# A change to a kernel

A Trainium2 kernel in raw Bass for eight cores. Each change is traced through the code before it is run; then its result is given, and at the end why.

## The inputs

From the reference program:

~~~python
kernel_name = 'mk_conv_seq_d1_conv_nchw256_4ce75c'
_drawn_inputs = setup_inputs
def setup_inputs(seed: int = 0):
    np.random.seed(seed)
    _w = jnp.asarray
    def _rec_inputs():
        import jax
        import jax.numpy as jnp
        _gk = jax.random.key(seed)
        x = -0.0002928 + 1 * jax.random.normal(jax.random.fold_in(_gk, 1), (4, 256, 64, 64), jnp.float32)
        return x
    x = _rec_inputs()
    def _L0_conv_setup():
        import jax, jax.numpy as jnp
        import numpy as np
        EPS = 1e-05
        key = jax.random.key(seed)
        ks = jax.random.split(key, 6)
        B, C, H, W = (4, 256, 64, 64)
        Cr = C // 4
        return {'x': jax.random.normal(ks[0], (B, C, H, W), dtype=jnp.float32), 'gamma': jax.random.normal(ks[1], (1,), dtype=jnp.float32), 'w1': jax.random.normal(ks[2], (Cr, C), dtype=jnp.float32) * 0.05, 'b1': jax.random.normal(ks[3], (Cr,), dtype=jnp.float32) * 0.05, 'w2': jax.random.normal(ks[4], (C, Cr), dtype=jnp.float32) * 0.05, 'b2': jax.random.normal(ks[5], (C,), dtype=jnp.float32) * 0.05}
    _L0_conv_all = _L0_conv_setup()
    _L0_conv_in = {k: v for k, v in _L0_conv_all.items() if k in ('gamma', 'w1', 'b1', 'w2', 'b2', )}
    del _L0_conv_all
    return {
        "x": x,
        "L0_conv_gamma": _L0_conv_in["gamma"],
        "L0_conv_w1": _L0_conv_in["w1"],
        "L0_conv_b1": _L0_conv_in["b1"],
        "L0_conv_w2": _L0_conv_in["w2"],
        "L0_conv_b2": _L0_conv_in["b2"],
    }
def setup_inputs(seed=0):
    import zlib
    import numpy as np
    out = dict(_drawn_inputs(seed))
    spreads = {}
    factors = {'L0_conv_w1': 3.122}
    for name, (base, spread) in spreads.items():
        noise = np.random.default_rng([zlib.crc32(name.encode()), seed]).standard_normal(out[name].shape)
        drawn = base * np.exp(spread * noise) if base else spread * noise
        out[name] = jnp.asarray(drawn.astype(out[name].dtype))
    for name, factor in factors.items():
        out[name] = (out[name] * factor).astype(out[name].dtype)
    return out
~~~

## The kernel

This version passes the check below. Parts that the changes do not touch are left out, as marked.

~~~python
import math
from collections import namedtuple
from contextlib import ExitStack
import numpy as np
import concourse.bass as bass
from concourse import mybir
F32 = mybir.dt.float32
F16 = mybir.dt.float16
I32 = mybir.dt.int32
ALU = mybir.AluOpType
ACT = mybir.ActivationFunctionType
AX = mybir.AxisListType
CORES = 8
P = 128
BLK = 512
TPB = BLK // P
RING = 4
# ... lines 18 to 21 left out
EPS = 1e-5
# ... lines 23 to 28 left out
GROUP = 2
PAIR_TILES = 2
def block_order(NB):
    QB = NB // 2
    columns = [b for i in range(QB) for b in (i, QB + i)]
    return [columns[1], columns[0]] + columns[2:]
def tile_order(NB, NT, CH, slots):
    QB, QT = NB // 2, NT // 2
    tiles, accs = [], []
# ... lines 38 to 42 left out
    def add(kind, row, blk, t, pv=False, first=False, last=False, kept=(), taken=(), pair=None):
# ... lines 44 to 53 left out
    for g in range((NT - QT) // GROUP):
        for blk in columns if g else block_order(NB):
# ... lines 56 to 64 left out
            for c in inside:
                if c < g * GROUP:
# ... lines 67 to 72 left out
    for p in range(len(pairs) + 1):
        if p < len(pairs):
            i, j = pairs[p]
            for t in range(TPB):
                add("direct", i * TPB + t, j, t, True, t == 0, t == TPB - 1, pair=p)
            accs.append(j)
        if p >= 1:
            i, j = pairs[p - 1]
            for t in range(TPB):
                add("flip", j * TPB + t, i, t, True, t == 0, t == TPB - 1, pair=p - 1)
            accs.append(i)
    own0 = len(tiles)
    for i in range(QB):
        for t in range(TPB):
            add("direct", i * TPB + t, i, t, True, t == 0, t == TPB - 1)
        accs.append(i)
    return tiles, accs
def attention_gate_kernel(nc, xt, xq, gamma, w1t, b1, w2t, b2, out):
    NB, _, _, C = xt.shape
    N = NB * BLK
    NT = N // P
    QB, QT = NB // 2, NT // 2
    NQ = N // 2
    R = w1t.shape[1]
    CH = C // P
    assert CH == 2 and NB == 8 and GROUP == 2
    KEEP_SLOTS = 32
    KEEP_COLS = PAIR_TILES * P
    tiles, accs = tile_order(NB, NT, CH, KEEP_SLOTS)
    prepared = block_order(NB)
    place = {b: idx for idx, b in enumerate(prepared)}
    TILES = len(tiles)
    by_v = [tile for tile in tiles if tile.v is not None]
    others = [tile for tile in tiles if tile.o is not None]
    ends = {tile.k: tile for tile in by_v if tile.last}
    keeping = {tile.k: n for n, tile in enumerate(tile for tile in tiles if tile.kept)}
    OTHERS = len(others)
    PER_GROUP = GROUP * NB
# ... lines 111 to 115 left out
    BY_ACT = 3
# ... lines 117 to 120 left out
    for tile in by_v:
        if tile.v >= len(by_v) - Z_LATE:
            continue
        z_copy[tile.v] = tile.t % Z_COPIES
        z_prior[tile.v] = newest.get((tile.blk, z_copy[tile.v]))
        newest[tile.blk, z_copy[tile.v]] = tile.v
    def column(row):
        return place[row // TPB] * TPB + row % TPB
    with ExitStack() as ctx:
        def sb(name, shape, dt):
            return ctx.enter_context(nc.sbuf_tensor(name, shape, dt))
        def sem(name):
            return ctx.enter_context(nc.semaphore(name))
        xh = sb("xh", [P, NT, CH, P], F16)
        xl = sb("xl", [P, NT, CH, P], F16)
        xTh = sb("xTh", [P, NT, C], F16)
        xTl = sb("xTl", [P, NT, C], F16)
        store = sb("store", [P, EXP_SLOTS, BLK], F32)
        x_in = store[:, 0:NB * TPB * C // BLK, :].rearrange("p s n -> p (s n)").rearrange("p (i t c) -> p i t c", i=NB, t=TPB)
# ... lines 140 to 144 left out
        s_wide = weight[:, 0:QB * BLK // 2].bitcast(F16).rearrange("p (i t j) -> p i t j", i=QB, t=TPB)
        found = cacc[:].rearrange("p k n -> p (k n)").bitcast(F16).rearrange("p (t k j) -> p t k j", t=NT, k=CH)
        zsum = sb("zsum", [P, Z_COPIES, NQ], F32)
        shift = sb("shift", [P, NQ], F16)
        TURN_SLOTS = 3
        keep = sb("keep", [P, KEEP_SLOTS, KEEP_COLS], F32)
        xTn = keep[:, 0:TURN_SLOTS * TPB * C // KEEP_COLS, :].rearrange("p s n -> p (s n)").rearrange(
            "p (u t c) -> p u t c", u=TURN_SLOTS, t=TPB)
# ... lines 153 to 160 left out
        identh = sb("identh", [P, P], F16)
# ... lines 162 to 165 left out
        stats = sb("stats", [P, NT, 6], F32)
        mv = sb("mv", [P, NT, 2], F32)
        ve = sb("ve", [P, NT], F32)
        half = sb("half", [P, NT], F32)
        r0 = sb("r0", [P, NT], F32)
        r1 = sb("r1", [P, NT], F32)
        r2 = sb("r2", [P, NT], F32)
        r3 = sb("r3", [P, NT], F32)
        rs = sb("rs", [P, NT], F32)
        offset = sb("offset", [P, BY_ACT * TPB], F32)
        negm = sb("negm", [P, TPB], F32)
        d1 = sb("d1", [P, NT], F32)
        scol = sb("scol", [P, NT], F32)
        nbias = sb("nbias", [P, NT], F32)
        vmin = sb("vmin", [P, 1], F32)
        low = sb("low", [1, 1], F32)
        flag = sb("flag", [1, 1], I32)
        smax = sb("smax", [P, NB], F32)
        srow = sb("srow", [P, NT], F32)
        z_part = sb("z_part", [P, 2, GROUP, NB], F32)
        z_row = sb("z_row", [P, 2, GROUP], F32)
        rz_row = sb("rz_row", [P, 2, GROUP], F32)
# ... lines 188 to 190 left out
        w_pair = sb("w_pair", [P, NT, 2], F16)
# ... lines 192 to 209 left out
        ps = ctx.enter_context(nc.psum_tensor("ps", [P, 8, BLK], F32))
        ACC = RING
        SIDE = RING - 1
        SUM_BANK, MIN_BANK = 7, 6
        W_COL, H_COL, Z_COL = TPB, TPB + NT, TPB + NT + 1
        def side_bank(i):
            return SIDE if i < QB - 1 else 1
        def acc_bank(n):
            return ACC + CH * (n % 2)
        passed = sem("passed")
        x_ld = [sem(f"x_ld{i}") for i in range(NB)]
        par_in = sem("par_in")
        consts = sem("consts")
        par_done = sem("par_done")
        st_done = sem("st_done")
# ... lines 225 to 244 stand in the diff
        turned_ps = sem("turned_ps")
        wide_ps = sem("wide_ps")
        shift_across = [sem(f"shift_across{i}") for i in range(1, QB)]
        shift_done = sem("shift_done")
# ... lines 249 to 252 left out
        mx_s = sem("mx_s")
        mx_done = sem("mx_done")
        mx_chain = sem("mx_chain")
# ... lines 256 to 260 left out
        mx_free = sem("mx_free")
# ... lines 262 to 295 left out
        y_ld = [sem(f"y_ld{j}") for j in range(QB)]
        y_done = sem("y_done")
# ... lines 298 to 305 stand in the diff
            i = tile.o // GROUP + BY_ACT
# ... lines 307 to 314 stand in the diff
            return z_added[v % E_SLOTS], 16 * (v // E_SLOTS + 1)
        def wait_apart(eng, *waits):
            for s, value in waits:
                eng.wait_ge(s, value)
            eng.sem_inc(passed, 1)
        z_wide = e_ring[:, by_v[-1].v % E_SLOTS, :]
        def copies_by(tile):
            if tile.pair is not None:
                return len(keeping) + tile.pair * TPB + tile.t + 1
            return len(keeping) + PAIRS * TPB + tile.blk * (TPB - 1) + min(tile.t + 1, TPB - 1)
        def cols(blk):
            return slice(blk * BLK, (blk + 1) * BLK)
        def channels(x, k, row, n):
            return x[:, row:row + n, k, :]
        def wide(frm):
            return frm.rearrange("p (t j) -> p t j", j=P)
        @block.sync
        def _(sp):
            for i, b in enumerate(prepared):
                sp.dma_start(x_in[:, i], xt[b]).then_inc(x_ld[i], 16)
            sp.dma_start(w1T[:], w1t.rearrange("(k p) r -> p k r", p=P)).then_inc(par_in, 16)
            sp.dma_start(w2T[:], w2t).then_inc(par_in, 16)
            sp.dma_start(b1c[:], b1.rearrange("(r a) -> r a", a=1)).then_inc(par_in, 16)
# ... lines 338 to 348 stand in the diff
                                           s_wide[:, i - 1].rearrange("p t j -> p (t j)")).then_inc(shift_across[i - 2], 16)
                wait_apart(sp, (xTl_done, i + 1))
                sp.dma_start_transpose(xl[:, n:n + TPB].rearrange("p t k j -> p (t k) j"),
                                       xTl[:, n:n + TPB, :].rearrange("p t c -> p (t c)")).then_inc(xl_across[i - 2], 16)
            wait_apart(sp, (w_done, OTHERS))
            for j in range(QB):
                sp.dma_start(y[:, j], xq[j]).then_inc(y_ld[j], 16)
            for j in range(QB):
                for k in range(CH):
                    wait_apart(sp, (y_done, j * CH + k + 1))
                    sp.dma_start(out[j][:, k], y[:, j, k]).then_inc(y_out, 16)
            sp.wait_ge(y_out, 16 * CH * QB)
        @block.gpsimd
        def _(pool):
# ... lines 363 to 366 left out
            nc.gpsimd.memset(zones[:], float(2.0 ** -Z_DOWN)).then_inc(consts, 1)
            nc.gpsimd.memset(zones16[:], float(2.0 ** -Z_DOWN)).then_inc(consts, 1)
# ... lines 369 to 400 stand in the diff
                wait_apart(pool, (e_done, v + 1), prior)
# ... lines 402 to 430 stand in the diff
                                                scale=rs[:, n:n + 1])
                last.then_inc(norm_act, 1)
# ... lines 433 to 445 stand in the diff
                act.wait_ge(xs_ps, 1)
# ... lines 447 to 466 stand in the diff
                pair, slot = tile.kept[0]
                n = len(tile.kept)
# ... lines 469 to 472 left out
                nc.scalar.copy(to, frm).then_inc(copy_done, 1)
            def row_exps(tile):
                g = tile.o // PER_GROUP
                act.wait_ge(s_ready, tile.k + 1)
                if tile.v is not None:
# ... lines 478 to 480 left out
                elif tile.o < PER_GROUP:
                    act.wait_ge(*normalised(tile.o // 2))
                if g >= 2 and tile.o % PER_GROUP == 0:
                    act.wait_ge(zrow_done, g - 1)
                n = column(tile.row)
                nc.scalar.activation(store[:, tile.o % EXP_SLOTS, :], ps[:, tile.bank, :], ACT.Exp,
                                     bias=nbias[:, n:n + 1], scale=float(2.0 ** (-2 * XS)),
                                     accum_out=z_part[:, g % 2, tile.t, tile.blk:tile.blk + 1]).then_inc(row_exp, 1)
            def keep_scores(tile):
                act.wait_ge(s_ready, tile.k + 1)
                act.wait_ge(sub_done, tile.v + 1)
                if tile.pair is not None:
                    nc.scalar.copy(s_mem[:, tile.pair % 2, tile.t, :], ps[:, tile.bank, :]).then_inc(copy_done, 1)
                elif tile.t < TPB - 1:
                    later = slice((tile.t + 1) * P, BLK)
                    nc.scalar.copy(s_mem[:, tile.blk % 2, tile.t, later], ps[:, tile.bank, later]).then_inc(copy_done, 1)
# ... lines 497 to 504 left out
                nc.scalar.activation(e_ring[:, v % E_SLOTS, :], t_ring[:, v % EXPONENTS, :], ACT.Exp).then_inc(e_done, 1)
            def high_weight(j):
# ... lines 507 to 515 stand in the diff
                    exps(tile.v)
                if tile.kind == "other":
                    row_exps(tile)
# ... lines 519 to 525 stand in the diff
                if 0 <= tile.k - (OWN0 - 2 * NB) < NB:
                    high_weight(tile.k - (OWN0 - 2 * NB))
                if tile.k == OWN0 + 2:
                    act.wait_ge(wcol_ps, 1)
                    nc.scalar.copy(w_pair[:, :, 0], ps[:, SIDE, W_COL:W_COL + NT]).then_inc(wh_done, 1)
            act.wait_ge(zb_done, QB)
            act.wait_ge(el_done, by_v[-1].v + 1)
            nc.scalar.copy(z_wide, ps[:, side_bank(QB - 1), :]).then_inc(zw_done, 1)
# ... lines 534 to 541 left out
        def _(dve):
            count = [0]
            def chained(ins):
# ... lines 545 to 552 left out
            def variances(i):
                dve.wait_ge(st_done, i + 1)
# ... lines 555 to 564 stand in the diff
                dve.wait_ge(ve_done, n + 1)
                chained(nc.vector.tensor_tensor(r1[:, s], r0[:, s], r0[:, s], ALU.mult))
                chained(nc.vector.tensor_tensor(r2[:, s], r1[:, s], ve[:, s], ALU.mult))
                chained(nc.vector.tensor_scalar(r3[:, s], r2[:, s], -0.5 * 2 ** XS, 1.5 * 2 ** XS, ALU.mult, ALU.add))
                chained(nc.vector.tensor_tensor(rs[:, s], r3[:, s], r0[:, s], ALU.mult))
            def tokens(to, i):
                for t in range(TPB):
                    n = i * TPB + t
                    last = nc.vector.tensor_scalar(to[:, t, :], x_in[:, i, t, :], mv[:, n, 0:1], rs[:, n:n + 1],
# ... lines 574 to 602 stand in the diff
            chained(nc.vector.reciprocal(d1[:], ve[:]))
            nc.vector.tensor_scalar(nbias[:], d1[:], C * EPS, ES * math.log(2.0) - C, ALU.mult, ALU.add)
            nc.vector.tensor_scalar(scol[:], d1[:], -C * EPS, C - ES * math.log(2.0), ALU.mult, ALU.add)
            dve.wait_ge(vminT, 1)
            nc.vector.tensor_reduce(low[:], ps[0:1, MIN_BANK, 0:P], AX.X, ALU.min).then_inc(fchain, 1)
            dve.wait_ge(fchain, 1)
            nc.vector.tensor_scalar(flag[:], low[:], VAR_SAFE, None, ALU.is_lt).then_inc(flag_done, 1)
            wait_apart(dve, (flag_done, 1))
            search = dve.alloc_register("search_dve")
# ... lines 612 to 624 stand in the diff
                        dve.wait_ge(mx_turn, i)
                        dve.wait_ge(mx_xh, i)
                    tokens(searched, i).then_inc(mx_norm, 1)
# ... lines 628 to 653 stand in the diff
                nc.vector.tensor_copy(s_wide[:, i], scol[:, n:n + TPB].unsqueeze(2).broadcast_to([P, TPB, P])
                                      ).then_inc(wide_done, 1)
            def sub(tile):
                dve.wait_ge(s_ready, tile.k + 1)
                if tile.o is not None and tile.o < PER_GROUP and tile.t == 0:
                    dve.wait_ge(*((shift_across[tile.blk - 1], 16) if tile.blk else (shift_done, 1)))
                if tile.v >= EXPONENTS:
                    dve.wait_ge(e_done, tile.v - EXPONENTS + 1)
                nc.vector.scalar_tensor_tensor(t_ring[:, tile.v % EXPONENTS, :], ps[:, tile.bank, :], float(2.0 ** (-2 * XS)),
                                               shift[:, cols(tile.blk)], ALU.mult, ALU.subtract).then_inc(sub_done, 1)
            def low_part(v):
# ... lines 665 to 667 left out
                nc.vector.tensor_tensor(el_ring[:, v % RING, :], e_ring[:, v % E_SLOTS, :], eh_ring[:, v % RING, :],
                                        ALU.subtract).then_inc(el_done, 1)
            def add_context(tile):
                n, bank = tile.acc, acc_bank(tile.acc)
                dve.wait_ge(pv_done, tile.v + 1)
                to = cacc[:, :, cols(tile.blk)]
                if n < QB:
                    nc.vector.tensor_copy(to, ps[:, bank:bank + CH, :]).then_inc(acc_done, 1)
                else:
                    dve.wait_ge(acc_done, n)
                    nc.vector.tensor_tensor(to, to, ps[:, bank:bank + CH, :], ALU.add).then_inc(acc_done, 1)
            def row_sums(g):
                dve.wait_ge(row_exp, (g + 1) * PER_GROUP)
                nc.vector.tensor_reduce(z_row[:, g % 2, :], z_part[:, g % 2], AX.X, ALU.add).then_inc(zrow_done, 1)
# ... lines 682 to 684 left out
            def add_weight(tile):
                g = tile.o // PER_GROUP
                to = weight[:, cols(tile.blk)]
# ... lines 688 to 690 left out
                if g == 0 and tile.t == 0:
                    nc.vector.tensor_scalar(to, frm, rz_row[:, 0, 0:1], None, ALU.mult).then_inc(w_done, 1)
                else:
                    nc.vector.scalar_tensor_tensor(to, frm, rz_row[:, g % 2, tile.t:tile.t + 1], to, ALU.mult, ALU.add
                                                   ).then_inc(w_done, 1)
            def whole_sums(i):
                for s in range(Z_COPIES):
                    dve.wait_ge(*added(newest[i, s]))
                nc.vector.tensor_tensor(zsum[:, 0, cols(i)], zsum[:, 0, cols(i)], zsum[:, 1, cols(i)], ALU.add
                                        ).then_inc(zt_done, 1)
            def own_sums(i):
# ... lines 702 to 704 left out
                nc.vector.tensor_scalar(rz_pair[:, 0, :], rz[:], float(2.0 ** (ZS - Z_DOWN)), None, ALU.mult).then_inc(rchain, 1)
                dve.wait_ge(rchain, 3 * i + 2)
                nc.vector.scalar_tensor_tensor(rz_pair[:, 1, :], rz[:], float(2.0 ** (ZS - Z_DOWN)), rz_pair[:, 0, :],
                                               ALU.mult, ALU.subtract).then_inc(rchain, 1)
# ... lines 709 to 714 left out
            def normalise_context(i):
# ... lines 716 to 723 left out
                for k in range(CH):
                    to = cacc[:, k, cols(i)]
                    nc.vector.scalar_tensor_tensor(to, to, float(2.0 ** -(XS + ZS)), by, ALU.mult, ALU.mult,
                                                   accum_out=csum[:, k, i:i + 1]).then_inc(cn_done, 1)
            def last_context():
                dve.wait_ge(pv_done, by_v[-1].v + 1)
                for k in range(CH):
                    nc.vector.scalar_tensor_tensor(t_ring[:, k, :], ps[:, acc_bank(len(accs) - 1) + k, :], float(2.0 ** -(XS + ZS)),
                                                   z_wide, ALU.mult, ALU.mult,
                                                   accum_out=csum[:, k, QB:QB + 1]).then_inc(cn_done, 1)
            def low_weight(j):
# ... lines 735 to 743 stand in the diff
                if tile is not None and tile.v is not None:
                    sub(tile)
# ... lines 746 to 750 left out
                if waiting is not None:
                    low_part(waiting)
                waiting = tile.v if tile is not None else None
# ... lines 754 to 766 stand in the diff
                if w % PER_GROUP == 0 and 1 <= w // PER_GROUP <= GROUPS:
                    row_sums(w // PER_GROUP - 1)
                if 0 <= k - 1 - (OWN0 - 2 * NB) < NB:
                    low_weight(k - 1 - (OWN0 - 2 * NB))
                if k == OWN0 + 3:
                    dve.wait_ge(wh_done, 1)
                    nc.vector.tensor_tensor(w_pair[:, :, 1], ps[:, SIDE, W_COL:W_COL + NT], w_pair[:, :, 0], ALU.subtract
                                            ).then_inc(wp_done, 1)
                if k == OWN0 + TPB + CH:
                    dve.wait_ge(o_ps, 1)
                    nc.vector.tensor_reduce(osum[:], ps[:, SIDE, 0:2 * CH].rearrange("p (k a) -> p k a", k=CH),
                                            AX.X, ALU.add).then_inc(gchain, 1)
# ... lines 779 to 781 left out
                    nc.vector.scalar_tensor_tensor(base[:], osum[:], float(2.0 ** -XS), xsum[:], ALU.mult, ALU.add
# ... lines 783 to 791 left out
            nc.vector.tensor_reduce(ctot[:], csum[:, :, 0:QB], AX.X, ALU.add).then_inc(gchain, 1)
            dve.wait_ge(gchain, 3)
            nc.vector.tensor_tensor(pool_in[:], ctot[:], base[:], ALU.add).then_inc(pin_done, 1)
            last_context()
            dve.wait_ge(cn_done, (QB + 1) * CH)
            to = cacc[:, :, cols(QB - 1)]
            nc.vector.tensor_tensor(to, to, t_ring[:], ALU.add).then_inc(cn_last, 1)
            dve.wait_ge(ez_done, CH)
            nc.vector.tensor_scalar(ez1[:], ez[:], 1.0, None, ALU.add).then_inc(gchain, 1)
# ... lines 801 to 804 left out
            nc.vector.tensor_scalar(gcw[:], cw[:], gam[:], None, ALU.mult).then_inc(gchain, 1)
            dve.wait_ge(gchain, 6)
            for j in range(QB):
# ... lines 808 to 810 left out
                for k in range(CH):
                    nc.vector.scalar_tensor_tensor(y[:, j, k, :], cacc[:, k, cols(j)], gcw[:, k:k + 1], y[:, j, k, :],
                                                   ALU.mult, ALU.add).then_inc(y_done, 1)
        @block.tensor
        def _(pe):
            def sums_x(i):
                pe.wait_ge(x_ld[i], 16)
                for t in range(0, TPB, CH):
                    last = nc.tensor.matmul(ps[0:1, SUM_BANK, :], ones[:], x_in[:, i, t:t + CH, :].rearrange("p t c -> p (t c)"),
                                            start=(i == 0 and t == 0), stop=(i == NB - 1 and t == TPB - CH))
# ... lines 821 to 829 stand in the diff
                before = tile.before
                if before is None:
# ... lines 832 to 835 left out
                    pe.wait_ge(copy_done, keeping[before.k] + 1)
                if before.kind == "direct":
# ... lines 838 to 866 stand in the diff
                    kept = [keep[:, unit, :] for _, unit in tile.taken]
                    copies = sum(1 for at in keeping if at < tile.k - tile.o % PER_GROUP)
                else:
                    kept = [s_mem[:, tile.blk % 2, u, :] for u in range(tile.t if tile.pair is None else 0)]
                    copies = copies_by(tile) - (tile.t < TPB - 1)
                new = len(kept) * P
                if new < BLK:
                    for k in range(CH):
                        for a, c in ((xh, xh), (xh, xl), (xl, xh)):
                            last = nc.tensor.matmul(wide(ps[:, slot, new:]), a[:, tile.row, k, :],
                                                    channels(c, k, tile.blk * TPB + len(kept), TPB - len(kept)),
                                                    start=(k == 0 and a is xh and c is xh), stop=(k == CH - 1 and a is xl))
                if kept:
                    pe.wait_ge(copy_done, copies)
                for i, scored in enumerate(kept):
                    last = nc.tensor.transpose(ps[:, slot, i * P:(i + 1) * P], scored[:, tile.t * P:(tile.t + 1) * P], identf[:])
                last.then_inc(s_ready, 1)
# ... lines 884 to 890 left out
            def context(tile):
                bank = acc_bank(tile.acc)
                pe.wait_ge(el_done, tile.v + 1)
# ... lines 894 to 905 stand in the diff
                                                start=(tile.first and a is xTh and c is eh_ring),
                                                stop=(tile.last and c is el_ring))
                last.then_inc(pv_done, 1)
            def gather_sums(i):
# ... lines 910 to 919 left out
                for t in range(TPB):
                    last = nc.tensor.matmul(ps[:, side_bank(i), t:t + 1], zsum[:, 0, i * BLK + t * P:i * BLK + (t + 1) * P],
                                            zones[:], start=True, stop=(i < QB - 1))
                    if i == QB - 1:
                        for late in by_v[-Z_LATE:]:
                            for e in (eh_ring, el_ring):
                                last = nc.tensor.matmul(ps[:, side_bank(i), t:t + 1], e[:, late.v % RING, t * P:(t + 1) * P],
                                                        zones16[:], start=False, stop=(late is by_v[-1] and e is el_ring))
                last.then_inc(zs_done, 1)
            def spread_sums(i):
                pe.wait_ge(rz_done, i + 1)
                for t in range(TPB):
                    for a in range(2):
                        last = nc.tensor.matmul(ps[:, side_bank(i), t * P:(t + 1) * P], rz_wide[:, a, t, :], identh[:],
                                                start=(a == 0), stop=(a == 1))
                last.then_inc(zb_done, 1)
            def weight_columns():
                pe.wait_ge(wl_cast, NB)
                pe.wait_ge(sub_done, tiles[OWN0 - 1].v + 1)
                for t in range(NT):
                    for w in (wh, wl):
                        last = nc.tensor.matmul(ps[:, SIDE, W_COL + t:W_COL + t + 1], w[:, t * P:(t + 1) * P], ones16[:],
                                                start=(w is wh), stop=(w is wl))
                last.then_inc(wcol_ps, 1)
            def other_sums(k, part):
                pe.wait_ge(wp_done, 1)
                o = 2 * k
                for t in range(part * QT, (part + 1) * QT):
                    nc.tensor.matmul(ps[:, SIDE, o:o + 2], xTh[:, t, k * P:(k + 1) * P], w_pair[:, t, :],
                                     start=(t == 0), stop=False)
                    nc.tensor.matmul(ps[:, SIDE, o:o + 1], xTl[:, t, k * P:(k + 1) * P], w_pair[:, t, 0:1],
                                     start=False, stop=(t == NT - 1))
            def token_sums():
                for k in range(CH):
                    for t in range(CH):
                        last = nc.tensor.matmul(ps[:, SIDE, 2 * CH + k:2 * CH + k + 1], x_row[0:1, t, k * P:(k + 1) * P],
                                                ones[0:1, :], start=(t == 0), stop=(t == CH - 1))
# ... lines 957 to 980 stand in the diff
                    for k in range(CH):
                        for t in range(TPB):
                            last = nc.tensor.transpose(ps[:, ACC + k, t * P:(t + 1) * P], searched[:, t, k * P:(k + 1) * P],
                                                       identf[:])
                    last.then_inc(mx_turn, 1)
                with pe.Fori(0, NT) as r:
                    for u in range(QB):
                        pe.wait_ge(mx_free, 1)
                        pe.sem_inc(mx_free, -1)
                        for j in range(2):
                            for k in range(CH):
# ... lines 992 to 1001 stand in the diff
                    if tiles[k].kind == "flip":
                        flipped(tiles[k])
                    else:
                        scores(tiles[k])
# ... lines 1006 to 1010 left out
                done = tiles[k - LAG] if k >= LAG else None
                if done is not None and done.v is not None:
# ... lines 1013 to 1039 left out
def kernel(x, L0_conv_gamma, L0_conv_w1, L0_conv_b1, L0_conv_w2, L0_conv_b2):
# ... lines 1041 to 1043 left out
    B, C, H, W = x.shape
    N = H * W
    NB, QB, CH = N // BLK, N // BLK // 2, C // P
# ... lines 1047 to 1054 left out
    for core in range(CORES):
        b, h = divmod(core, CORES // B)
        tokens = np.roll(x[b].reshape(C, N), -h * (N // 2), axis=1)
        xt = np.ascontiguousarray(tokens.reshape(C, NB, TPB, P).transpose(1, 3, 2, 0))
# ... lines 1059 to 1069 left out
~~~

## The check

Each version is built for the chip and then run in the instruction-level simulator with its race detector on. The run must end, and the outputs must be finite and agree with the reference within bounds. A version can fail by a data race, a semaphore race, a deadlock, NaN or inf, wrong values, a read of memory that it has not written, or a refusal by the build. The simulator fills memory that was never written with NaN and refuses most reads of bytes that still belong to an earlier tile.

## Change 1, to the kernel above

~~~diff
--- before.py
+++ after.py
@@ -225,20 +225,17 @@
         ag_done = sem("ag_done")
         ve_done = sem("ve_done")
         pow_done = sem("pow_done")
-        rs_done = sem("rs_done")
         rs_pool = sem("rs_pool")
         pchain = sem("pchain")
         norm_act = sem("norm_act")
         norm_done = sem("norm_done")
-        xTh_act = sem("xTh_act")
-        xTh_pool = sem("xTh_pool")
+        xTh_done = sem("xTh_done")
         xTl_done = sem("xTl_done")
         xs_ps = sem("xs_ps")
         xsum_done = sem("xsum_done")
         xrow_done = sem("xrow_done")
-        xh_done = sem("xh_done")
         xl_done = sem("xl_done")
-        xh_across = [sem(f"xh_across{i}") for i in range(2, NB)]
+        xh_across = [sem(f"xh_across{i}") for i in range(NB)]
         xl_across = [sem(f"xl_across{i}") for i in range(2, NB)]
         dchain = sem("dchain")
         wide_done = sem("wide_done")
@@ -298,8 +295,8 @@
         cn_last = sem("cn_last")
         y_out = sem("y_out")
         block = ctx.enter_context(nc.Block())
-        CHUNKS = [0, 1, 2, 4, 6, 8]
-        ACT_CASTS = BY_ACT + 1
+        CHUNKS = [0, 1, 2, 3, 5, 8]
+        POOL_ROOTS = 3
         def prepares(tile):
             if tile.o is None or tile.o >= PER_GROUP or tile.t != GROUP - 1:
                 return 0
@@ -307,8 +304,6 @@
             return i if BY_ACT < i < NB else 0
         def normalised(i):
             return (norm_act, i + 1) if i < BY_ACT else (norm_done, i - BY_ACT + 1)
-        def cast(i):
-            return (xTh_act, i + 1) if i < ACT_CASTS else (xTh_pool, i - ACT_CASTS + 1)
         def chunk(n):
             return slice(CHUNKS[n] * TPB, CHUNKS[n + 1] * TPB)
         def added(v):
@@ -338,11 +333,13 @@
             with nc.allow_non_contiguous_dma(reason="a few hundred bytes"):
                 sp.dma_start(b2c[:], b2.rearrange("(k p) -> p k", p=P)).then_inc(par_in, 16)
             sp.dma_start(gam[:], gamma.rearrange("(a g) -> a g", a=1).broadcast_to([P, 1])).then_inc(par_in, 16)
-            for i in range(2, NB):
+            for i in range(NB):
                 n = prepared[i] * TPB
-                wait_apart(sp, cast(i))
+                wait_apart(sp, (xTh_done, i + 1))
                 sp.dma_start_transpose(xh[:, n:n + TPB].rearrange("p t k j -> p (t k) j"),
-                                       xTh[:, n:n + TPB, :].rearrange("p t c -> p (t c)")).then_inc(xh_across[i - 2], 16)
+                                       xTh[:, n:n + TPB, :].rearrange("p t c -> p (t c)")).then_inc(xh_across[i], 16)
+                if i < 2:
+                    continue
                 if i - 1 < QB:
                     wait_apart(sp, (wide_done, i))
                     sp.dma_start_transpose(shift[:, cols(i - 1)].rearrange("p (t j) -> p t j", t=TPB),
@@ -369,32 +366,35 @@
             pool.wait_ge(consts, 6)
             nc.gpsimd.affine_select(out=identf[:], in_=identf[:], compare_op=ALU.not_equal, fill=1.0, base=0,
                                     pattern=[[-1, P]], channel_multiplier=1).then_inc(consts, 1)
+            def guarded(n):
+                pool.wait_ge(ag_done, CHUNKS[n + 1])
+                s = chunk(n)
+                nc.gpsimd.tensor_scalar(ve[:, s], mv[:, s, 1], EPS, None, ALU.add).then_inc(ve_done, 1)
             def power(n):
                 pool.wait_ge(ve_done, n + 1)
                 s = chunk(n)
                 nc.gpsimd.tensor_tensor(r0[:, s], ve[:, s], half[:, s], ALU.pow).then_inc(pow_done, 1)
             def roots(n):
-                s, one = chunk(n), slice(CHUNKS[n] * TPB, (CHUNKS[n] + 1) * TPB)
+                s, first = chunk(n), 5 * n
+                if n:
+                    pool.wait_ge(rs_pool, n)
                 pool.wait_ge(pow_done, n + 1)
                 nc.gpsimd.tensor_tensor(r1[:, s], r0[:, s], r0[:, s], ALU.mult).then_inc(pchain, 1)
-                nc.gpsimd.tensor_scalar(negm[:], mv[:, one, 0], -1.0, None, ALU.mult).then_inc(pchain, 1)
-                pool.wait_ge(pchain, 1)
+                nc.gpsimd.tensor_scalar(negm[:], mv[:, s, 0], -1.0, None, ALU.mult).then_inc(pchain, 1)
+                pool.wait_ge(pchain, first + 1)
                 nc.gpsimd.tensor_tensor(r2[:, s], r1[:, s], ve[:, s], ALU.mult).then_inc(pchain, 1)
-                pool.wait_ge(pchain, 3)
+                pool.wait_ge(pchain, first + 3)
                 nc.gpsimd.tensor_scalar(r3[:, s], r2[:, s], -0.5 * 2 ** XS, 1.5 * 2 ** XS, ALU.mult, ALU.add).then_inc(pchain, 1)
-                pool.wait_ge(pchain, 4)
+                pool.wait_ge(pchain, first + 4)
                 nc.gpsimd.tensor_tensor(rs[:, s], r3[:, s], r0[:, s], ALU.mult).then_inc(pchain, 1)
-                pool.wait_ge(pchain, 5)
-                nc.gpsimd.tensor_tensor(offset[:, one], negm[:], rs[:, one], ALU.mult).then_inc(rs_pool, 1)
-            def high_transposed(i):
-                wait_apart(pool, normalised(i))
-                n = prepared[i] * TPB
-                nc.gpsimd.tensor_copy(xTh[:, n:n + TPB, :], xTn[:, i % TURN_SLOTS]).then_inc(xTh_pool, 1)
-            def low_transposed(i):
-                wait_apart(pool, cast(i))
-                n = prepared[i] * TPB
-                nc.gpsimd.tensor_tensor(xTl[:, n:n + TPB, :], xTn[:, i % TURN_SLOTS], xTh[:, n:n + TPB, :], ALU.subtract
-                                        ).then_inc(xTl_done, 1)
+                pool.wait_ge(pchain, first + 5)
+                nc.gpsimd.tensor_tensor(offset[:, s], negm[:], rs[:, s], ALU.mult).then_inc(rs_pool, 1)
+            def low_transposed(i, tiles=range(TPB)):
+                wait_apart(pool, (xTh_done, i + 1))
+                for t in tiles:
+                    n = prepared[i] * TPB + t
+                    nc.gpsimd.tensor_tensor(xTl[:, n, :], xTn[:, i % TURN_SLOTS, t, :], xTh[:, n, :], ALU.subtract
+                                            ).then_inc(xTl_done, 1)
             def add_sums(tile):
                 v = tile.v
                 prior = (z_zero, 1) if z_prior[v] is None else added(z_prior[v])
@@ -402,29 +402,26 @@
                 nc.gpsimd.dma_start(zsum[:, z_copy[v], cols(tile.blk)], e_ring[:, v % E_SLOTS, :], accum_op=ALU.add
                                     ).then_inc(z_added[v % E_SLOTS], 16)
             nc.gpsimd.memset(zsum[:], 0.0).then_inc(z_zero, 1)
-            power(0)
-            power(1)
+            for n in range(POOL_ROOTS):
+                guarded(n)
+                power(n)
+                roots(n)
             low_transposed(0)
-            power(2)
-            roots(2)
-            low_transposed(1)
+            guarded(3)
             power(3)
-            low_transposed(2)
+            low_transposed(1, range(0, 2))
+            guarded(4)
+            low_transposed(1, range(2, TPB))
             power(4)
-            low_transposed(3)
             for tile in tiles:
                 if tile.v in z_copy:
                     add_sums(tile)
-                if prepares(tile):
-                    if prepares(tile) >= ACT_CASTS:
-                        high_transposed(prepares(tile))
-                    low_transposed(prepares(tile))
         @block.scalar
         def _(act):
             act.wait_ge(consts, 7)
             nc.scalar.copy(identh[:], identf[:]).then_inc(par_done, 1)
             def normalise(i):
-                act.wait_ge(*((rs_done, i + 1) if i < 2 else (rs_pool, 1)))
+                act.wait_ge(rs_pool, i + 1)
                 for t in range(TPB):
                     n = i * TPB + t
                     last = nc.scalar.activation(xTn[:, i, t, :], x_in[:, i, t, :], ACT.Identity, bias=offset[:, n:n + 1],
@@ -433,13 +430,9 @@
             def high_transposed(i):
                 act.wait_ge(*normalised(i))
                 n = prepared[i] * TPB
-                nc.scalar.copy(xTh[:, n:n + TPB, :], xTn[:, i % TURN_SLOTS]).then_inc(xTh_act, 1)
-            def high(i):
-                act.wait_ge(turned_ps, 2 * i + 1)
-                for k in range(CH):
-                    nc.scalar.copy(channels(xh, k, prepared[i] * TPB, TPB), wide(ps[:, ACC + k, :])).then_inc(xh_done, 1)
+                nc.scalar.copy(xTh[:, n:n + TPB, :], xTn[:, i % TURN_SLOTS]).then_inc(xTh_done, 1)
             def low(i):
-                act.wait_ge(turned_ps, 2 * i + 2)
+                act.wait_ge(turned_ps, i + 1)
                 for k in range(CH):
                     nc.scalar.copy(channels(xl, k, prepared[i] * TPB, TPB), wide(ps[:, ACC + k, :])).then_inc(xl_done, 1)
             def row_of_x():
@@ -447,20 +440,20 @@
                 nc.scalar.copy(x_row[:], ps[0:1, SUM_BANK, :].rearrange("p (t c) -> p t c", t=CH)).then_inc(xrow_done, 1)
             normalise(0)
             high_transposed(0)
-            high(0)
             normalise(1)
             high_transposed(1)
+            normalise(2)
             low(0)
-            high(1)
-            normalise(2)
             high_transposed(2)
-            low(1)
             act.wait_ge(par_in, 16 * 5)
             nc.scalar.mul(nb2[:], b2c[:], -1.0).then_inc(par_done, 1)
+            low(1)
+            act.wait_ge(wide_ps, 1)
+            nc.scalar.copy(shift[:, cols(0)], ps[:, MIN_BANK, :]).then_inc(shift_done, 1)
             act.wait_ge(shifts_final, 1)
             def keep_rows(tile):
                 if tile.o == PER_GROUP:
-                    act.wait_ge(xTl_done, NB)
+                    act.wait_ge(xTl_done, TPB * NB)
                 if not tile.kept:
                     return
                 act.wait_ge(s_ready, tile.k + 1)
@@ -507,9 +500,6 @@
                 act.wait_ge(w_done, OTHERS)
                 nc.scalar.copy(wh[:, cols(j)], weight[:, cols(j)]).then_inc(wh_cast, 1)
             for tile in tiles:
-                if tile.k == 1:
-                    act.wait_ge(wide_ps, 1)
-                    nc.scalar.copy(shift[:, cols(0)], ps[:, ACC, :]).then_inc(shift_done, 1)
                 if tile.kind == "direct":
                     keep_scores(tile)
                 if tile.v is not None:
@@ -519,7 +509,7 @@
                     keep_rows(tile)
                     if tile.o == 1:
                         high_transposed(BY_ACT)
-                    if BY_ACT < prepares(tile) < ACT_CASTS:
+                    if prepares(tile):
                         high_transposed(prepares(tile))
                     if tile.o == PER_GROUP // 2 - 1:
                         row_of_x()
@@ -555,10 +545,6 @@
                 for t in range(i * TPB, (i + 1) * TPB):
                     last = nc.vector.bn_aggr(mv[:, t, :], stats[:, t, :])
                 last.then_inc(ag_done, 1)
-            def guarded(n):
-                dve.wait_ge(ag_done, CHUNKS[n + 1])
-                s = chunk(n)
-                nc.vector.tensor_scalar(ve[:, s], mv[:, s, 1], EPS, None, ALU.add).then_inc(ve_done, 1)
             def inverse_roots(n, chained):
                 s = chunk(n)
                 dve.wait_ge(pow_done, n + 1)
@@ -574,29 +560,17 @@
                                                    ALU.subtract, ALU.mult)
                 return last
             def normalise(i):
-                dve.wait_ge(xTl_done, i - TURN_SLOTS + 1)
+                dve.wait_ge(xTl_done, TPB * (i - TURN_SLOTS + 1))
                 tokens(xTn[:, i % TURN_SLOTS], i).then_inc(norm_done, 1)
+            def low_transposed(i):
+                wait_apart(dve, (xTh_done, i + 1))
+                n = prepared[i] * TPB
+                nc.vector.tensor_tensor(xTl[:, n:n + TPB, :], xTn[:, i % TURN_SLOTS], xTh[:, n:n + TPB, :], ALU.subtract
+                                        ).then_inc(xTl_done, TPB)
             dve.wait_ge(consts, 7)
-            def scales(n):
-                inverse_roots(n, chained)
-                s = chunk(n)
-                nc.vector.scalar_tensor_tensor(offset[:, s], mv[:, s, 0], -1.0, rs[:, s], ALU.mult, ALU.mult
-                                               ).then_inc(rs_done, 1)
             for i in range(NB):
                 statistics(i)
-                if i < 2:
-                    variances(i)
-                    guarded(i)
-                    if i == 0:
-                        scales(0)
-                    continue
-                if i == 2:
-                    scales(1)
-                    continue
-                if i % 2:
-                    variances(i - 1)
-                    variances(i)
-                    guarded((i + 1) // 2)
+                variances(i)
             dve.wait_ge(ag_done, NB)
             nc.vector.tensor_reduce(vmin[:], mv[:, :, 1], AX.X, ALU.min).then_inc(vmin_done, 1)
             dve.wait_ge(ve_done, len(CHUNKS) - 1)
@@ -612,13 +586,13 @@
             dve.reg_load(search, flag[0:1, 0:1])
             with dve.If_ne(search, 0):
                 dve.wait_ge(dchain, count[0])
-                dve.wait_ge(rs_pool, 1)
+                dve.wait_ge(rs_pool, POOL_ROOTS)
                 again = [0]
                 def chained_here(ins):
                     again[0] += 1
                     ins.then_inc(mx_roots, 1)
                     dve.wait_ge(mx_roots, again[0])
-                for n in range(3, len(CHUNKS) - 1):
+                for n in range(POOL_ROOTS, len(CHUNKS) - 1):
                     inverse_roots(n, chained_here)
                 for i in range(NB):
                     if i:
@@ -628,26 +602,27 @@
                     dve.wait_ge(mx_norm, i + 1)
                     dve.sem_inc(mx_tokens, 1)
                     dve.wait_ge(mx_turn, i + 1)
-                    n = prepared[i] * TPB
-                    nc.vector.tensor_copy(found[:, n:n + TPB], ps[:, ACC:ACC + CH, :].rearrange("p k (t j) -> p t k j", j=P)
+                    nc.vector.tensor_copy(found[:, i * TPB:(i + 1) * TPB], ps[:, ACC:ACC + CH, :].rearrange("p k (t j) -> p t k j", j=P)
                                           ).then_inc(mx_xh, 1)
                 dve.wait_ge(mx_xh, NB)
                 dve.sem_inc(mx_free, 1)
-                for r in range(NT):
-                    n = column(r)
+                with dve.Fori(0, NT) as r:
                     for u in range(QB):
-                        dve.wait_ge(mx_s, QB * r + u + 1)
+                        dve.wait_ge(mx_s, 1)
+                        dve.sem_inc(mx_s, -1)
                         nc.vector.tensor_reduce(smax[:, u * 2:(u + 1) * 2], ps[:, ACC:ACC + 2, :], AX.X, ALU.max
                                                 ).then_inc(mx_done, 1)
-                        dve.wait_ge(mx_done, QB * r + u + 1)
+                        dve.wait_ge(mx_done, 1)
+                        dve.sem_inc(mx_done, -1)
                         dve.sem_inc(mx_free, 1)
-                    nc.vector.tensor_reduce(srow[:, n:n + 1], smax[:], AX.X, ALU.max).then_inc(mx_chain, 1)
-                    dve.wait_ge(mx_chain, r + 1)
+                    nc.vector.tensor_reduce(srow[:, bass.ds(r, 1)], smax[:], AX.X, ALU.max).then_inc(mx_chain, 1)
+                    dve.wait_ge(mx_chain, 1)
+                    dve.sem_inc(mx_chain, -1)
                 nc.vector.tensor_scalar(nbias[:], srow[:], -2.0 ** (-2 * XS), ES * math.log(2.0), ALU.mult, ALU.add
                                         ).then_inc(mx_chain, 1)
                 nc.vector.tensor_scalar(scol[:], srow[:], 2.0 ** (-2 * XS), -ES * math.log(2.0), ALU.mult, ALU.add
                                         ).then_inc(mx_chain, 1)
-                dve.wait_ge(mx_chain, NT + 2)
+                dve.wait_ge(mx_chain, 2)
             dve.sem_inc(shifts_final, 1)
             def widen(i):
                 n = place[i] * TPB
@@ -735,9 +710,11 @@
                 dve.wait_ge(wh_cast, j + 1)
                 nc.vector.tensor_tensor(wl[:, cols(j)], weight[:, cols(j)], wh[:, cols(j)], ALU.subtract).then_inc(wl_cast, 1)
             widen(0)
-            dve.wait_ge(rs_pool, 1)
+            widen(1)
+            wait_apart(dve, (xTl_done, TPB * 2))
+            low_transposed(2)
+            inverse_roots(POOL_ROOTS, chained)
             normalise(BY_ACT)
-            widen(1)
             waiting = None
             for k in range(TILES + LAG + 2):
                 tile = tiles[k] if k < TILES else None
@@ -754,13 +731,14 @@
                 if k - LAG - 1 in ends and ends[k - LAG - 1] is not by_v[-1]:
                     add_context(ends[k - LAG - 1])
                 if k == GROUP:
-                    inverse_roots(3, chained)
                     widen(2)
                 if k == 2 * GROUP:
-                    inverse_roots(4, chained)
+                    inverse_roots(POOL_ROOTS + 1, chained)
                     widen(3)
                 if tile is not None and prepares(tile):
                     normalise(prepares(tile))
+                if tile is not None and tile.o is not None and tile.t == GROUP - 1 and BY_ACT < tile.o // GROUP + BY_ACT <= NB:
+                    low_transposed(tile.o // GROUP + BY_ACT - 1)
                 w = k - PAIR0 + OTHERS if tile is None or tile.o is None else tile.o
                 if 0 <= w - W_LAG < OTHERS:
                     add_weight(others[w - W_LAG])
@@ -821,9 +799,8 @@
                 return last
             def turned_shifts():
                 pe.wait_ge(wide_done, 1)
-                pe.wait_ge(xl_done, CH * 2)
                 for t in range(TPB):
-                    last = nc.tensor.matmul(ps[:, ACC, t * P:(t + 1) * P], s_wide[:, 0, t, :], identh[:],
+                    last = nc.tensor.matmul(ps[:, MIN_BANK, t * P:(t + 1) * P], s_wide[:, 0, t, :], identh[:],
                                             start=True, stop=True)
                 last.then_inc(wide_ps, 1)
             def free_bank(tile):
@@ -838,29 +815,22 @@
                     pe.wait_ge(copy_done, copies_by(before))
                 if before.v is not None:
                     pe.wait_ge(sub_done, before.v + 1)
-            def turned(x, i):
+            def turned_low(i):
+                pe.wait_ge(xTl_done, TPB * (i + 1))
+                if i:
+                    pe.wait_ge(xl_done, CH * i)
                 for k in range(CH):
                     for t in range(TPB):
-                        last = nc.tensor.matmul(ps[:, ACC + k, t * P:(t + 1) * P], x[:, prepared[i] * TPB + t, k * P:(k + 1) * P],
+                        last = nc.tensor.matmul(ps[:, ACC + k, t * P:(t + 1) * P], xTl[:, prepared[i] * TPB + t, k * P:(k + 1) * P],
                                                 identh[:], start=True, stop=True)
                 last.then_inc(turned_ps, 1)
-            def turned_high(i):
-                pe.wait_ge(*cast(i))
-                if i:
-                    pe.wait_ge(xl_done, CH * i)
-                turned(xTh, i)
-            def turned_low(i):
-                pe.wait_ge(xTl_done, i + 1)
-                pe.wait_ge(xh_done, CH * (i + 1))
-                turned(xTl, i)
             def scores(tile):
                 free_bank(tile)
                 if tile.o is not None and tile.o < PER_GROUP and tile.t == 0:
+                    pe.wait_ge(xh_across[place[tile.blk]], 16)
                     if place[tile.blk] < 2:
-                        pe.wait_ge(xh_done, CH * (place[tile.blk] + 1))
                         pe.wait_ge(xl_done, CH * (place[tile.blk] + 1))
                     else:
-                        pe.wait_ge(xh_across[place[tile.blk] - 2], 16)
                         pe.wait_ge(xl_across[place[tile.blk] - 2], 16)
                 slot = tile.bank
                 if tile.kind == "other":
@@ -894,12 +864,12 @@
                 if tile.first and tile.acc >= 2:
                     pe.wait_ge(acc_done, tile.acc - 1)
                 if tile.v == 0:
-                    pe.wait_ge(xTl_done, 1)
+                    pe.wait_ge(xTl_done, TPB)
                     pe.wait_ge(shift_done, 1)
                 if tile.first and tile.acc == 1:
                     pe.wait_ge(xrow_done, 1)
                 if tile.o == 2 * PER_GROUP:
-                    pe.wait_ge(xTl_done, NB)
+                    pe.wait_ge(xTl_done, TPB * NB)
                 for k in range(CH):
                     for a, c in ((xTh, eh_ring), (xTl, eh_ring), (xTh, el_ring)):
                         last = nc.tensor.matmul(ps[:, bank + k, :], a[:, tile.row, k * P:(k + 1) * P], c[:, tile.v % RING, :],
@@ -957,24 +927,18 @@
                 last.then_inc(o_ps, 1)
             pe.wait_ge(consts, 7)
             pe.wait_ge(par_done, 1)
-            for i in range(3):
+            for i in range(NB - 2):
                 sums_x(i)
-            turned_high(0)
-            sums_x(3)
             turned_low(0)
-            sums_x(4)
-            turned_high(1)
-            scores(tiles[0])
-            scores(tiles[1])
-            sums_x(5)
+            sums_x(NB - 2)
             pe.wait_ge(vmin_done, 1)
             nc.tensor.matmul(ps[0:1, MIN_BANK, 0:P], vmin[:], identf[:], start=True, stop=True).then_inc(vminT, 1)
-            turned_low(1)
+            scores(tiles[0])
             wait_apart(pe, (flag_done, 1))
             search = pe.alloc_register("search_pe")
             pe.reg_load(search, flag[0:1, 0:1])
             with pe.If_ne(search, 0):
-                pe.wait_ge(xl_done, CH * 2)
+                pe.wait_ge(xl_done, CH)
                 with pe.Fori(0, NB):
                     pe.wait_ge(mx_tokens, 1)
                     pe.sem_inc(mx_tokens, -1)
@@ -992,10 +956,11 @@
                                 last = nc.tensor.matmul(wide(ps[:, ACC + j, :]), found[:, bass.ds(r, 1), k, :],
                                                         channels(found, k, (u * 2 + j) * TPB, TPB), start=(k == 0), stop=(k == CH - 1))
                         last.then_inc(mx_s, 1)
+                pe.wait_ge(mx_free, 1)
+            turned_low(1)
+            scores(tiles[1])
             turned_shifts()
             for k in range(GROUP, TILES + LAG):
-                if k == 3 * GROUP:
-                    sums_x(NB - 2)
                 if k == 3 * GROUP + 1:
                     sums_x(NB - 1).then_inc(xs_ps, 1)
                 if k < TILES:
~~~

### Trace

1. Hunks in order.
 - Semaphores: `rs_done`, `xTh_act`, `xTh_pool`, `xh_done` go. `xTh_done` arrives, and `xh_across` grows from 6 to 8.
 - Constants: `CHUNKS = [0, 1, 2, 3, 5, 8]`, `POOL_ROOTS = 3`; `cast` goes.
 - SP: `xh` is transposed by DMA for all 8 blocks; `continue` skips the rest for i < 2.
 - Pool: gains `guarded`, three `roots`, and a `low_transposed` per 128-token tile for blocks 0 and 1 (`ve`, `negm`, `offset`, `pchain`, `xTl`, `xTl_done`).
 - Act: `high` goes; every `high_transposed` is here; the `shift` copy reads `MIN_BANK`.
 - DVE: statistics simplified; `low_transposed` with `xTl_done` +TPB; the search loop becomes `Fori`.
 - PE: `turned_low` only; `turned_shifts` uses bank 6; the `xTl_done` waits in `context` are scaled by TPB.

2. Chunks and Pool roots. Chunks 0, 1, 2 are one block each, so slices 0:4, 4:8, 8:12. `negm` is [P, 4] and `offset` is [P, 12], so they fit. `roots` adds five to `pchain` (r1, negm, r2, r3, rs); with `first = 5 * n` the last wait is 5, 10, 15. `negm` is overwritten in trip n only after `pool.wait_ge(rs_pool, n)`, which follows the previous `offset` read. `mv[:, s]` was awaited in `guarded` by `pool.wait_ge(ag_done, CHUNKS[n + 1])`. The waits at first+3, +4 and +5 each need all increments issued so far. This hunk holds together.

3. Could the start deadlock? DVE waits `ve_done` 5, so it needs `guarded(4)` on Pool, which sits after `low_transposed(0)` and half of `low_transposed(1)`. These need `xTh_done` 1 and 2. Act gives them from `normalise(0)` and `normalise(1)`, which wait only for `rs_pool` 1 and 2, produced earlier on Pool. Act then meets `low(0)`, waiting for `turned_ps` 1, and PE's `turned_low(0)` needs `xTl_done` 4 from Pool. PE's `vmin_done` comes from DVE before the `ve_done` wait. Act's `wide_ps` wait needs `turned_shifts`, which needs `widen(0)` after `shifts_final`; DVE reaches that without Act's later work. No cycle appears.

4. Bank 6. `turned_shifts` writes `ps[:, MIN_BANK, ...]`. DVE reads the minimum from that bank before `flag_done`, and PE waits for `flag_done` first. Act's copy out increments `shift_done`, and `context` waits for it at `tile.v == 0`, ahead of any write of accumulator 1 into banks 6 and 7. Closed.

5. `xl` through banks 4 and 5. `turned_low(1)` waits `xl_done` 2, so `low(0)` has read both banks. In the search branch PE waits `xl_done` CH first. The first scores wait `xh_across[place]` 16 plus `xl_done`. Closed. Whether the search branch is entered depends on a threshold in lines left out.

6. The unit of `xTl_done`. Pool's tile loop does `.then_inc(xTl_done, 1)` four times per block, giving 4 after block 0 and 8 after block 1. DVE's version ends in `.then_inc(xTl_done, TPB)`, giving 12 after block 2 and 32 after block 7. DVE starts block 2 only after `wait_apart(dve, (xTl_done, TPB * 2))`, so the two producers are ordered.

7. Are all waiters scaled? Act: `act.wait_ge(xTl_done, TPB * NB)`. DVE `normalise`: `TPB * (i - TURN_SLOTS + 1)`; for i = 3 that is 4, block 0 done. PE: `TPB * (i + 1)`, `TPB`, `TPB * NB`. SP remains. Its hunk covers old lines 338 to 348 and ends with the `shift` transpose. The printed line after it is untouched: `wait_apart(sp, (xTl_done, i + 1))`, followed by `sp.dma_start_transpose(xl[:, n:n + TPB]..., xTl[:, n:n + TPB, :]...)`.

8. By hand for i = 2: SP needs `xTh_done` 3 (Act has copied block 2's high part), `wide_done` 2 (DVE has finished `widen(1)`), then `xTl_done` >= 3. The last is met by the third tile of block 0. The bytes read are `xTl` of `prepared[2]`, written by DVE's `low_transposed(2)`, which raises the count from 8 to 12. Does another wait on SP order it? `wide_done` 2 is signalled by `widen(1)`, which stands before `low_transposed(2)` in DVE's program, so it does not cover the write. `xTh_done` 3 comes from Act and is a prerequisite of that write, not its result. The DMA is therefore unordered with the write.

9. A middle trip, i = 5: the wait is 6, met by Pool's second tile of block 1, while block 5 ends at 24. SP needs only `xTh_done` 6, the same condition on which DVE's `low_transposed(5)` starts. Last trip, i = 7: wait 8 against 32. All six trips are short. Could the reverse order hold, with DVE's write waiting for the DMA's read? DVE waits only for `xTh_done` and its slots, not for `xl_across[i - 2]` before this write. Neither direction has an edge.

10. Could SP's earlier transposes provide the order? The Trainium skill (DMA page) gives the completion semaphore as the ordering a kernel author has, and says a wait happens on the issuing sequencer before dispatch. Earlier DMAs on the queue carry no signal from DVE's write. The finding stands: `xTl` blocks 2 to 7 are read by SP with no edge to their writer.

11. Remaining places. `xTn` slot reuse: DVE's `normalise(3)` waits `xTl_done` 4, so slot 0 has been consumed by block 0's subtraction, which itself follows `xTh_done` 1. `normalise(BY_ACT)` comes after `low_transposed(2)`. Later, `low_transposed(o // GROUP + BY_ACT - 1)` supplies blocks 3 to 7 at o = 3, 5, ..., 11. These hold.

12. Weighing: the stale `i + 1` on SP lacks the order on every schedule. Depending on timing, the DMA may also pick up bytes not yet written, but the access pair itself is unordered in all six trips and the race detector is on. The forecast is a data race on `xTl` between SP's transpose DMA into `xl` and DVE's subtraction, starting with block 2.

Verdict before the run: it fails with a data race (chance of passing: 3 in 100).

### Result

The version failed with a data race.

~~~text
RaceCondition: Single-core race (core 0)
READ(xTl) without proper synchronization with prior op WRITE(xTl) which is DVE instruction #73, but this READ is only synchronized with DVE instructions through #72. The current op is SDMA packets on HWDGE queue of SP (qSPDynamicHW) engines 0,1,2,3,4,5,6,7,8,9,10,11,12,13,14,15 (#17 on engine 0).
Prior Instruction I-2443 : DVE TensorTensor out=[dt.float16@xTl_set+1024:[[8192, 128], [1, 1024]]] in=[dt.float32@keep_set+2048:[[8192, 128], [1, 1024]], dt.float16@xTh_set+1024:[[8192, 128], [1, 1024]]] op=AluOpType.subtract  update:S[xTl_done]+=4
Current Instruction I-79 :  SP DmaTransposeAnt out=[dt.float16@xl_set+1024:[[8192, 128], [128, 8], [1, 128]]] in=[dt.float16@xTl_set+1024:[[8192, 128], [1, 1024]]] tile_src_rows=16 tile_src_cols=128  update:S[xl_across2]+=16
~~~

## Trying a fix

Steps 7 and 8 already found this. The READ is SP's transpose I-79 for i = 2, ending in `xl_across2`. The unordered WRITE is I-2443, DVE #73, adding 4 to `xTl_done`. SP's ordering through #72 misses it. The other printed `xTl_done` waits carry TPB.

~~~diff
--- before.py
+++ after.py
@@ -345,5 +345,5 @@
                     sp.dma_start_transpose(shift[:, cols(i - 1)].rearrange("p (t j) -> p t j", t=TPB),
                                            s_wide[:, i - 1].rearrange("p t j -> p (t j)")).then_inc(shift_across[i - 2], 16)
-                wait_apart(sp, (xTl_done, i + 1))
+                wait_apart(sp, (xTl_done, TPB * (i + 1)))
                 sp.dma_start_transpose(xl[:, n:n + TPB].rearrange("p t k j -> p (t k) j"),
                                        xTl[:, n:n + TPB, :].rearrange("p t c -> p (t c)")).then_inc(xl_across[i - 2], 16)
~~~

SP now waits for 12, 16, up to 32, each reached only when the block it reads is written. The new risk is a deadlock. DVE writes block i for i from 3 at other tile 2i - 3, while its scores first need the transpose at tile 2i, and block 2 is written before the loop. `normalise` needs only counts reached earlier, so no cycle appears. What remains is a second fault in the rewritten start or in lines left out. Chance of passing: 88 in 100.

The patched version passed the check.

The pass confirms that the scaled wait removes the reported race and, in the simulator, brings no deadlock; the patched version was not run on a chip. The patch cures the fault, because each count SP waits for includes the increment on the write it reads. It keeps the per-tile counting and the rest of the change, and gives up only the early start that was the fault. The printed code shows no other place to mend.

## Why change 1 failed

The rule that decides the case is the Trainium skill's: engines run unsynchronized and are ordered only by semaphores, so a DMA that reads what an engine wrote must be ordered after that write, for instance by a wait on a count that includes its increment or by a chain of waits that leads back to it. Before the change each block added 1 to `xTl_done`, so the same `i + 1` was exact. A chip could transpose stale `xTl` into `xl`; not run there.

The trace in hindsight. The forecast was right and so was the cause, found in steps 6 to 9. The counts 4, 8, 12, 24 and 32 recompute. Step 9's words that SP at i = 5 "needs only `xTh_done` 6" are to be read beside the `xTl_done` wait of 6 that the same step states; there is no `wide_done` wait in that trip, since `i - 1 < QB` fails. Steps 3, 4 and 11, and step 5 outside the search branch, agree with the pass of the patched version, which differs in that one line. The threshold of the search branch is not printed, as step 5 notes, and the pass does not by itself support what step 5 says of it.

To carry over. When a change makes a semaphore count finer units (tiles instead of blocks), list every wait on it across all engines, including lines outside the diff, and recompute each threshold from the new increments.
